# Decoder block with causal linear attention, cross-attention, feed-forward and expert layers

A Trainium2 kernel in raw Bass, and a series of changes to it. Each change is traced through the code, then its result is given.

The kernel runs 32 token tiles through a software pipeline of steps, each of which handles several tiles at different stages: tile K gets its key transposes and denominators, M its numerators and output projection, B its cross-attention, V its values and F its normalised input. PE writes products into four shared PSUM banks and four score banks, ACT and DVE copy or combine them into SBUF, and the Pool engine and DMA queues do the rest. Queries, keys, running key sums and their products live in `arena`, in slots that alternate between groups of four tiles, while buffers such as `rdx` have a single slot. The order between engines, and between dependent instructions of one engine, comes from semaphores whose waits name exact counts per tile or group. Feed-forward and expert phases follow the steps.

## The inputs

The reference program's inputs, by name, type and shape:

~~~text
x: float32 [4, 1024, 256]
ctx_1024: float32 [4, 77, 256]
mask_BxSxS2_ik0: int32 [4, 1024, 77]
L0_attn_qkv_w: float32 [768, 256]
L0_attn_qkv_b: float32 [768]
L0_attn_out_w: float32 [256, 256]
L0_attn_out_b: float32 [256]
L0_xattn_Wq: float32 [256, 256]
L0_xattn_bq: float32 [256]
L0_xattn_Wk: float32 [256, 256]
L0_xattn_bk: float32 [256]
L0_xattn_Wv: float32 [256, 256]
L0_xattn_bv: float32 [256]
L0_xattn_Wo: float32 [256, 256]
L0_xattn_bo: float32 [256]
L0_ffn_index_b: int32 [512]
L0_ffn_index_t: int32 [512]
L0_ffn_sw1: float32 [128, 256]
L0_ffn_sb1: float32 [128]
L0_ffn_sw2: float32 [128, 256]
L0_ffn_sb2: float32 [128]
L0_ffn_sw3: float32 [256, 128]
L0_ffn_sb3: float32 [256]
L0_ffn_s_ln_g: float32 [128]
L0_ffn_s_ln_b: float32 [128]
L0_ffn_sg_w: float32 [1, 256]
L0_ffn_sg_b: float32 [1]
L0_ffn_eg_w: float32 [8, 256]
L0_ffn_eg_b: float32 [8]
L0_ffn_exp_bias: float32 [8]
L0_ffn_ew1: float32 [8, 128, 256]
L0_ffn_eb1: float32 [8, 128]
L0_ffn_ew2: float32 [8, 128, 256]
L0_ffn_eb2: float32 [8, 128]
L0_ffn_ew3: float32 [8, 256, 128]
L0_ffn_eb3: float32 [8, 256]
L0_ffn_sel_ln_g: float32 [128]
L0_ffn_sel_ln_b: float32 [128]
~~~

## The kernel

This version passes the check below. Parts that the changes do not touch are left out, as marked.

~~~python
from collections import namedtuple
from contextlib import ExitStack
import concourse.bass as bass
from concourse import mybir
F32 = mybir.dt.float32
BF16 = mybir.dt.bfloat16
I32 = mybir.dt.int32
U32 = mybir.dt.uint32
ALU = mybir.AluOpType
ACT = mybir.ActivationFunctionType
P = 128
NB, S, D = 4, 1024, 256
TPB = S // P
NT = NB * TPB
CH = D // P
NH, HD = 16, 16
HC = NH // CH
HV = HD + 1
RG = 4
KX = 77
HF = 128
NE = 8
MT = 512 // P
EPS = 1e-6
LN_EPS = 1e-5
FAR = 3e38
LOW = 1e30
XSCALE = 1.0 / 16.0
GT = 4
NG = NT // GT
GW = GT * P
AHEAD = 8
BLOCKS = (2, 3, 0, 1)
NS = NT + 5
def wait(eng, sem, value):
    if value > 0:
        eng.wait_ge(sem, value)
def decoder_block(nc, A):
    ctx = ExitStack()
    with ctx:
        def sb(name, shape, dt=F32):
            return ctx.enter_context(nc.sbuf_tensor(name, shape, dt))
        def sem(name):
            return ctx.enter_context(nc.semaphore(name))
# ... lines 45 to 124 left out
        def kt(slot, ch):
            return arena[:, slot, ch * GW:(ch + 1) * GW]
        def qall(slot, ch):
            return arena[:, slot, (CH + ch) * GW:(CH + ch + 1) * GW]
        def qpar(slot, ch, par):
            k = 2 * CH + 2 * ch + par
            return arena[:, slot, k * GW:(k + 1) * GW]
        def ksum(slot, ch):
            return arena[:, 2, (CH * slot + ch) * GW:(CH * slot + ch + 1) * GW]
        def qkc(slot, ch):
            k = 2 * CH + CH * slot + ch
            return arena[:, 2, k * GW:(k + 1) * GW]
# ... lines 137 to 190 left out
        sbank = [ctx.enter_context(nc.psum_tensor(f"sbank{i}", [P, 512], F32)) for i in range(RG)]
        bank = [ctx.enter_context(nc.psum_tensor(f"bank{i}", [P, 512], F32)) for i in range(4)]
# ... lines 193 to 235 left out
        def tok(t):
            return slice((t % GT) * P, (t % GT + 1) * P)
        def starts(t):
            return t % TPB == 0
        def is_tile(t):
            return 0 <= t < NT
        def updates(t):
            return t - t // TPB
        @block.sync
        def _(sp):
            def load(dst, src, done):
                sp.dma_start(dst, src).then_inc(done, 16)
            def wide(name, n=P):
                return A[name].partition_broadcast(n)
            def chunks(name):
                return A[name].rearrange("(c p) n -> p c n", p=P)
# ... lines 252 to 267 left out
            load(ln_b[:, :], A["ln_b"], w_ffn_in)
            for g in range(3, NG):
                load(x[:, g * GT:(g + 1) * GT, :], x_v[g], x_in[g])
            sp.wait_ge(x1_ready, 1)
            load(we_12[:, :, :, :], A["we_12"].rearrange("e (c p) n -> p e c n", p=P), w_moe_in)
            load(we_3[:, :, :], A["we_3"].rearrange("e p n -> p e n"), w_moe_in)
# ... lines 274 to 280 left out
            for t in range(NT):
                sp.wait_ge(x2_ready, t + 1)
                sp.dma_start(rows_v[t], x[:, t, :]).then_inc(rows_stored[t // GT], 16)
            for g in range(NG):
                sp.wait_ge(out_ready, GT * (g + 1))
                sp.dma_start(out_v[g], x[:, g * GT:(g + 1) * GT, :]).then_inc(out_stored, 16)
            sp.wait_ge(out_stored, 16 * NG)
            sp.wait_ge(scattered, 16 * MT)
        @block.tensor
        def _(pe):
            def transpose(dst, src):
                return pe.transpose(dst, src, ident[:, :])
            def tr_h1(t, dst):
                wait(pe, h1_ready, t + 1)
                for ch in range(CH):
                    mm = transpose(dst[:, ch * P:(ch + 1) * P], h1[:, t % 2, ch * P:(ch + 1) * P])
                mm.then_inc(t1_done, 1)
            def qk_block(g, blk, dst):
                wait(pe, h1t_ready, GT * (g + 1))
                cb = BLOCKS[blk]
                for ch in range(CH):
                    mm = pe.matmul(dst[:, :], w_qkv[:, ch, cb * P:(cb + 1) * P], h1t[:, g % 3, ch, :],
                                   start=(ch == 0), stop=(ch == CH - 1))
                mm.then_inc(qk_done, 1)
            def values(t):
                wait(pe, h1t_ready, t + 1)
                for ch in range(CH):
                    mm = pe.matmul(bank[0][:, 0:D], h1t[:, (t // GT) % 3, ch, tok(t)], w_qkv[:, ch, 2 * D:3 * D],
                                   start=(ch == 0), stop=(ch == CH - 1))
                mm.then_inc(v_done, 1)
            def scores(t):
                slot = (t // GT) % 2
                wait(pe, qk_ready, 4 * (t // GT) + 2)
                wait(pe, qpar_ready, 4 * (t // GT + 1))
                wait(pe, s_masked, 2 * t)
# ... lines 316 to 324 left out
            def from_state(t):
                slot = (t // GT) % 2
                wait(pe, h1t_ready, min(t + 1 + AHEAD + 1, NT))
                wait(pe, x2_ready, t - 2)
                wait(pe, state_ready, 2 * updates(t - 1) + 2)
                for ch in range(CH):
                    for r in range(RG):
                        rows = slice(32 * r, 32 * r + 32)
                        pe.matmul(bank[3][rows, ch * P:(ch + 1) * P],
                                  state[rows, (t - 1) % 3, ch, :, :].rearrange("p s e -> p (s e)"),
                                  qall(slot, ch)[rows, tok(t)], start=(ch == 0), stop=False, skip_group_check=True)
            def numerators(t):
                wait(pe, h1t_ready, min(t + 1 + AHEAD + 1, NT))
                wait(pe, x2_ready, t - 2)
                first = starts(t)
                wait(pe, s_masked, 2 * t + 2)
                wait(pe, s_pooled, 2 * t + 2)
                wait(pe, v_ready, t + 1)
                for ch in range(CH):
                    for par in range(2):
                        for r in range(RG):
                            head = HC * ch + 2 * r + par
                            v_of = vp[:, t % 3, head // 2, 32 * par:32 * par + 32]
                            mm = pe.matmul(bank[3][32 * r:32 * r + 32, ch * P:(ch + 1) * P], v_of,
                                           s_t[:, r, 2 * ch + par, :], start=(first and ch + par == 0),
                                           stop=(ch + par == 2), skip_group_check=True)
                mm.then_inc(num_done, 1)
            def step(pe, i):
                K, M, B, F, V = i, i - 1, i - 3, i + AHEAD, i + 1
                g = i // GT + 1
                if is_tile(M):
                    scores(M)
                if is_tile(B):
                    wait(pe, h2_ready, B + 1)
                    wait(pe, pt_ready, B)
                    for ch in range(CH):
                        mm = transpose(bank[1][:, ch * P:(ch + 1) * P], h2[:, B % 2, ch * P:(ch + 1) * P])
                    mm.then_inc(t2_done, 1)
                if is_tile(F):
                    wait(pe, x2_ready, i - 3)
                    tr_h1(F, bank[3])
                if is_tile(K):
                    wait(pe, qk_ready, 4 * (K // GT) + 2)
                    if is_tile(B):
                        wait(pe, h2t_ready, B + 1)
                    for ch in range(CH):
                        mm = transpose(bank[1][:, ch * P:(ch + 1) * P], kt((K // GT) % 2, ch)[:, tok(K)])
                    mm.then_inc(ktr_done, 1)
                if is_tile(K):
                    wait(pe, qkc_ready, 2 * (K // GT) + 2)
                    wait(pe, rdt_ready, K)
                    for ch in range(CH):
                        mm = pe.matmul(bank[2][:, ch * HC:(ch + 1) * HC], qkc((K // GT) % 2, ch)[:, tok(K)], head8[:, :],
                                       start=(ch == 0), stop=(ch == CH - 1), skip_group_check=True)
                    mm.then_inc(den_done, 1)
                if is_tile(M) and not starts(M):
                    from_state(M)
                if is_tile(V):
                    wait(pe, qk_ready, min(4 * NG, 4 * g + i % GT))
                    wait(pe, x1_ready, i - 1)
                    values(V)
                if is_tile(K) and (K + 1) % TPB:
                    wait(pe, ktok_ready, K + 1)
                    wait(pe, den_ready, K + 1)
                    wait(pe, v_ready, K + 1)
                    for ch in range(CH):
                        for r in range(RG):
                            col = D + ch * 2 * HD
                            v_of = vp[:, K % 3, RG * ch + r, :].rearrange("p (s e) -> p s e", s=2)[:, :, 0:HD]
                            mm = pe.matmul(bank[2][32 * r:32 * r + 32, col:col + 2 * HD],
                                           k_tok[:, K % 2, ch * P + 32 * r:ch * P + 32 * r + 32], v_of,
                                           start=True, stop=True, skip_group_check=True)
                    mm.then_inc(st_done, 1)
                if is_tile(B):
                    if is_tile(K):
                        wait(pe, ktok_ready, K + 1)
                    wait(pe, h2t_ready, B + 1)
                    off = (B // TPB) * KX
                    for ch in range(CH):
                        mm = pe.matmul(bank[1][:, 0:KX], h2t[:, B % 2, ch, :], w_score[:, ch, off:off + KX],
                                       start=(ch == 0), stop=(ch == CH - 1))
                    mm.then_inc(sc_done, 1)
                if g < NG:
                    wait(pe, v_ready, V + 1)
                    qk_block(g, i % GT, bank[0])
                if is_tile(M):
                    numerators(M)
                if is_tile(B):
                    wait(pe, exp_done, B + 1)
                    transpose(bank[1][0:KX, 0:P], prob[:, B % 2, :]).then_inc(ptr_done, 1)
                if is_tile(K):
                    wait(pe, rdx_ready, K + 1)
                    wait(pe, state_ready, 2 * (updates(K) + ((K + 1) % TPB != 0)))
                    for ch in range(CH):
                        mm = transpose(bank[2][:, ch * P:(ch + 1) * P], rdx[:, ch * P:(ch + 1) * P])
                    mm.then_inc(rdt_done, 1)
                if is_tile(M):
                    wait(pe, attn_ready, M + 1)
                    if is_tile(V):
                        wait(pe, v_ready, V + 1)
                    wait(pe, qk_ready, min(4 * NG, 4 * g + i % GT + 1))
                    for ch in range(CH):
                        mm = pe.matmul(bank[0][:, 0:D], attn_t[:, M % 2, ch, :], w_out[:, ch, :],
                                       start=(ch == 0), stop=(ch == CH - 1))
                    mm.then_inc(out_done, 1)
                if is_tile(B):
                    wait(pe, pt_ready, B + 1)
                    if is_tile(M):
                        wait(pe, attn_ready, M + 1)
                    pe.matmul(bank[3][:, 0:D], prob_t[:, B % 2, :], w_value[0:KX, B // TPB, :], start=True, stop=True)\
                        .then_inc(px_done, 1)
            def prep(pe):
                pe.wait_ge(w_x_in, 16 * 7)
                pe.wait_ge(qk_ready, 4)
                for n, (w, out) in enumerate(((w_xk, 0), (w_xv, 2))):
                    for fo in range(CH):
                        for ec in range(CH):
                            mm = pe.matmul(sbank[out + fo][:, 0:NB * KX], w[:, ec, fo * P:(fo + 1) * P],
                                           ctx_t[:, ec, :], start=(ec == 0), stop=(ec == CH - 1))
                        mm.then_inc(prep_pe, 1)
                for eo in range(CH):
                    pe.wait_ge(prep_act, 2)
                    for fc in range(CH):
                        mm = pe.matmul(sbank[eo][:, 0:NB * KX], w_xq[:, fc, eo * P:(eo + 1) * P],
                                       xk_t[:, fc, :], start=(fc == 0), stop=(fc == CH - 1))
                    mm.then_inc(prep_pe, 1)
                pe.wait_ge(prep_act, 4)
                pe.wait_ge(prep_dve, 1)
                for fc in range(CH):
                    mm = pe.matmul(sbank[2][:, 0:NB * KX], bq_wide[:, fc, :], xk_t[:, fc, :],
                                   start=(fc == 0), stop=(fc == CH - 1))
                mm.then_inc(prep_pe, 1)
                for pr in range(2):
                    if pr:
                        pe.wait_ge(prep_act, 5)
                    for i in range(2):
                        bt = 2 * pr + i
                        for fc in range(CH):
                            mm = pe.matmul(sbank[3 - 3 * pr][0:KX, i * D:(i + 1) * D], xv_t[:, fc, bt * KX:(bt + 1) * KX],
                                           w_xo[:, fc, :], start=(fc == 0), stop=(fc == CH - 1))
                    mm.then_inc(prep_pe, 1)
                pe.wait_ge(prep_act, 6)
                pe.wait_ge(prep_dve, 3)
                pe.matmul(sbank[1][:, 0:D], lnb_wide[:, :], w_3[:, :], start=True, stop=False, skip_group_check=True)
                pe.matmul(sbank[1][:, D:2 * D], mean128[:, :], w_3c[:, :], start=False, stop=True,
                          skip_group_check=True).then_inc(prep_pe, 1)
            def ffn(pe, n):
                if n + 1 < NG:
                    G = n + 1
# ... lines 474 to 478 left out
                    mm.then_inc(t3_done, 1)
                if 0 <= n < NG:
                    wait(pe, h3t_ready, 2 * (n + 1))
                    wait(pe, th_ready, n)
                    wait(pe, z_ready, n)
                    for blk in range(2):
                        for ch in range(CH):
                            mm = pe.matmul(sbank[2 + blk][:, :], w_12[:, ch, blk * HF:(blk + 1) * HF], h3t[:, n % 2, ch, :],
                                           start=(ch == 0), stop=(ch == CH - 1))
                        mm.then_inc((x1_done, x12_done)[blk], 1)
                if 0 <= n - 1 < NG:
                    G = n - 1
# ... lines 491 to 504 left out
            pe.wait_ge(w_qkv_in, 16)
            for blk in range(4):
                qk_block(0, blk, sbank[blk])
            values(0)
            for t in range(GT, AHEAD):
# ... lines 510 to 518 left out
            for i in range(NT + 4):
                step(pe, i)
            pe.wait_ge(x1_ready, NT)
            pe.wait_ge(x2_ready, NT)
            pe.wait_ge(rdt_ready, NT)
            pe.wait_ge(s_masked, 2 * NT)
            pe.wait_ge(s_copied, 2 * NT)
            for n in range(-1, NG + 1):
                ffn(pe, n)
            pe.wait_ge(w_moe_in, 16 * 9)
# ... lines 529 to 550 left out
            for i in range(MT + 2):
                if i < MT:
                    pe.wait_ge(sel_ready, i) if i else None
                    for e in range(NE):
                        mm = pe.matmul(sbank[1 + e // 4][:, (e % 4) * P:(e % 4 + 1) * P],
                                       onehot16[:, i, e:e + 1].to_broadcast([P, P]), ident16[:, :],
                                       start=True, stop=True)
                    mm.then_inc(sel_pe, 1)
# ... lines 559 to 582 left out
        def _(act):
            def copy(dst, src):
                return act.activation(dst, src, ACT.Copy)
            def flat(t):
                return t.rearrange("p c n -> p (c n)")
            def norm_h1(t, mean_rstd, rstd):
                wait(act, t1_done, t - 1)
                act.activation(h1[:, t % 2, :], x[:, t, :], ACT.Identity, bias=mean_rstd, scale=rstd)\
                    .then_inc(h1_ready, 1)
            def evict_h1(t, src):
                wait(act, t1_done, t + 1)
                copy(h1t[:, (t // GT) % 3, :, tok(t)], src[:, 0:D].rearrange("p (c n) -> p c n", c=CH))\
                    .then_inc(h1t_ready, 1)
            def parities(g, ch):
                for par in range(2):
                    wait(act, qk_ready, 4 * g + 3 + ch)
                    wait(act, s_done, GT * (g - 1))
                    act.activation(qpar(g % 2, ch, par), qall(g % 2, ch), ACT.Identity, scale=parity[:, par:par + 1])\
                        .then_inc(qpar_ready, 1)
            def step(act, i):
                K, M, B, F = i, i - 1, i - 3, i + AHEAD
                g, blk = i // GT + 1, i % GT
                if is_tile(F):
                    if i == 0:
                        act.wait_ge(first_chain, 12)
                        norm_h1(F, nr_first[:, AHEAD:AHEAD + 1], r_first[:, AHEAD:AHEAD + 1])
                    else:
                        wait(act, nr_ready, i)
                        norm_h1(F, nr[:, i - 1, 0:1], rr[:, i - 1, 0:1])
                if is_tile(M):
                    for r in range(2):
                        wait(act, s_done, M + 1)
                        wait(act, num_done, M)
                        copy(flat(s_t[:, r, :, :]), sbank[r][:, :]).then_inc(s_copied, 1)
                if is_tile(B):
                    wait(act, t2_done, B + 1)
                    wait(act, sc_done, B - 1)
                    copy(flat(h2t[:, B % 2]), bank[1][:, 0:D]).then_inc(h2t_ready, 1)
                if is_tile(F):
                    evict_h1(F, bank[3])
                if is_tile(K):
                    wait(act, ktr_done, K + 1)
                    wait(act, st_done, updates(K - 1))
                    copy(k_tok[:, K % 2, :], bank[1][:, 0:D]).then_inc(ktok_ready, 1)
                    wait(act, rden_ready, K + 1)
                    wait(act, rdt_done, K)
                    copy(rdx[:, :].rearrange("p (h e) -> p h e", e=HD),
                         rden[:, K % 2, :].unsqueeze(2).to_broadcast([P, NH, HD])).then_inc(rdx_ready, 1)
                if is_tile(B):
                    wait(act, nmx_ready, B + 1)
                    wait(act, ptr_done, B - 1)
                    wait(act, rsum_done, B - 1)
                    act.activation(prob[:, B % 2, :], sc[:, B % 2, :], ACT.Exp, bias=nmx[:, B % 2:B % 2 + 1], scale=XSCALE,
                                   accum_out=psum_[:, B % 2:B % 2 + 1]).then_inc(exp_done, 1)
                    wait(act, ptr_done, B + 1)
                    wait(act, px_done, B - 1)
                    copy(prob_t[:, B % 2, :], bank[1][0:KX, 0:P]).then_inc(pt_ready, 1)
                if is_tile(K):
                    wait(act, rdt_done, K + 1)
                    wait(act, attn_ready, K - 1)
                    copy(rden_t[:, K % 2, :], bank[2][:, 0:D]).then_inc(rdt_ready, 1)
                if g < NG and blk >= 2:
                    parities(g, blk - 2)
            def prep(act):
                act.wait_ge(w_x_in, 16 * 7)
                for n, (dst, i) in enumerate(((xk_t, 1), (xv_t, 2))):
                    for fo in range(CH):
                        act.wait_ge(prep_pe, 2 * n + fo + 1)
                        act.activation(dst[:, fo, :], sbank[2 * n + fo][:, 0:NB * KX], ACT.Identity,
                                       bias=b_xqkv[:, i, fo:fo + 1]).then_inc(prep_act, 1)
                for eo in range(CH):
                    act.wait_ge(prep_pe, 5 + eo)
                    copy(w_score[:, eo, :], sbank[eo][:, 0:NB * KX]).then_inc(prep_act, 1)
                act.wait_ge(prep_pe, 7)
                copy(c_score[:, :], sbank[2][:, 0:NB * KX]).then_inc(prep_act, 1)
            def norm_h3(G):
                for j in range(GT):
                    t = GT * G + j
                    s = t + 4
                    wait(act, nr_ready, s + 1)
                    wait(act, t3_done, G)
                    wait(act, x2_ready, t + 1)
                    act.activation(h3[:, j, :], x[:, t, :], ACT.Identity, bias=nr[:, s, 2:3], scale=rr[:, s, 2:3])\
                        .then_inc(h3_ready, 1)
            def ffn(act, n):
                if n + 1 < NG:
                    G = n + 1
                    for ch in range(CH):
                        wait(act, t3_done, G + 1)
                        wait(act, x12_done, G - 1)
                        copy(h3t[:, G % 2, ch, :], sbank[ch][:, :]).then_inc(h3t_ready, 1)
                if n + 2 < NG:
                    norm_h3(n + 2)
                if 0 <= n < NG:
                    wait(act, x1_done, n + 1)
                    wait(act, u_ready, n)
# ... lines 679 to 686 left out
            act.dma_start(iota8[:, :], A["iota8"]).then_inc(consts_in, 16)
            act.dma_start(w_out[:, :, :], A["w_out"].rearrange("(c p) n -> p c n", p=P)).then_inc(w_attn_in, 16)
            act.dma_start(b_out[:, :], A["b_out"].partition_broadcast(P)).then_inc(w_attn_in, 16)
            for h in range(2):
# ... lines 691 to 697 left out
            act.wait_ge(consts_in, 16 * 4)
            parities(0, 0)
            parities(0, 1)
            prep(act)
            for i in range(NT + 4):
                step(act, i)
            norm_h3(0)
            for n in range(-1, NG):
                ffn(act, n)
            act.wait_ge(be3_pe, 1)
            act.activation(we_3[:, :, :], we_3[:, :, :], ACT.Identity, scale=ln_g[:, 1:2]).then_inc(w3e_ready, 1)
            for m in range(MT):
                act.wait_ge(hgt_pe, m + 1)
                copy(flat(hgt[:, m]), bank[m][:, 0:D]).then_inc(hgt_ready, 1)
            act.wait_ge(logit_ready, 1)
            act.activation(e_log[:, :, :], logit[:, :, :], ACT.Exp, scale=-1.0).then_inc(elog_done, 1)
            act.wait_ge(oht_pe, 1)
            copy(flat(onehot_t), sbank[0][0:NE, 0:MT * P]).then_inc(oht_ready, 1)
            act.wait_ge(pair_ready, 1)
            act.activation(pair_e[:, :, :], pair_d[:, :, :], ACT.Exp).then_inc(pair_exp, 1)
            for i in range(MT + 1):
                if i < MT:
                    act.wait_ge(sel_pe, i + 1)
                    for k in range(2):
                        last = copy(sel[:, i, 4 * k:4 * k + 4, :].rearrange("p e t -> p (e t)"), sbank[1 + k][:, :])
                    last.then_inc(sel_ready, 1)
                    act.wait_ge(gx12_pe, i + 1)
                    act.activation(g_th[:, i, :], bank[i][:, 0:HF], ACT.Tanh, scale=0.5).then_inc(gth_done, 1)
                if i >= 1:
                    act.wait_ge(gztr_pe, i)
                    copy(g_znt[:, i - 1, :], sbank[3][:, 0:P]).then_inc(gznt_ready, 1)
        @block.vector
        def _(dve):
            def heads(t):
                return t.rearrange("p (a s e) -> p a s e", s=2, e=HD)
            def qk_evict(n, src):
                g, blk = n // 4, n % 4
                wait(dve, qk_done, n + 1)
                wait(dve, s_done, GT * (g - 1))
                wait(dve, num_done, GT * (g - 2))
                cb = BLOCKS[blk]
                dst = kt(g % 2, blk) if blk < 2 else qall(g % 2, blk - 2)
                dve.tensor_scalar(dst, src[:, :], b_qk[:, cb:cb + 1], EPS, ALU.add, ALU.max).then_inc(qk_ready, 1)
            def v_evict(t):
                wait(dve, v_done, t + 1)
                wait(dve, num_done, t - 2)
                v_of = vp[:, t % 3].rearrange("p a (s e) -> p a s e", s=2)[:, :, :, 0:HD]
                dve.tensor_tensor(v_of, heads(bank[0][:, 0:D]), heads(b_v[:, :]), ALU.add).then_inc(v_ready, 1)
            def sum_keys(g, ch):
                wait(dve, qk_ready, 4 * g + ch + 1)
                wait(dve, ksum_ready, 2 * g + ch - 1)
                wait(dve, qkc_ready, 2 * g - 2)
                before = 0.0 if g % 2 == 0 else ksum((g - 1) % 2, ch)[:, GW - 1:GW]
                dve.tensor_tensor_scan(ksum(g % 2, ch), kt(g % 2, ch), zero1[:, 0:1].to_broadcast([P, GW]), before,
                                       ALU.add, ALU.add).then_inc(ksum_ready, 1)
            def by_queries(g, ch):
                wait(dve, qk_ready, 4 * g + 3 + ch)
                wait(dve, ksum_ready, 2 * g + ch + 1)
                wait(dve, den_done, GT * (g - 1))
                dve.tensor_tensor(qkc(g % 2, ch), ksum(g % 2, ch), qall(g % 2, ch), ALU.mult).then_inc(qkc_ready, 1)
            def new_state(t):
# ... lines 759 to 761 left out
                wait(dve, state_ready, 2 * u)
                added = bank[2][:, D:D + CH * 2 * HD].rearrange("p (c s e) -> p c s e", c=CH, s=2)
                for par in range(2):
                    own = parity[:, par:par + 1]
# ... lines 766 to 772 left out
            def step(dve, i):
                K, M, X1, B, X2, V, L = i, i - 1, i - 2, i - 3, i - 4, i + 1, i + AHEAD + 1
                g = i // GT + 1
                if is_tile(X1):
                    wait(dve, out_done, X1 + 1)
                    wait(dve, x_biased, X1 + 1)
                    dve.tensor_tensor(x[:, X1, :], bank[0][:, 0:D], x[:, X1, :], ALU.add).then_inc(x1_ready, 1)
                norms = []
                if is_tile(L):
# ... lines 782 to 790 left out
                if is_tile(M):
                    for r in range(2, RG):
                        wait(dve, s_done, M + 1)
                        wait(dve, num_done, M)
                        dve.tensor_tensor(s_t[:, r, :, :], sbank[r][:, :].rearrange("p (s q) -> p s q", s=4),
                                          causal[:, :].unsqueeze(1).to_broadcast([P, 4, P]), ALU.mult)\
                            .then_inc(s_masked, 1)
                for k, t in norms:
                    if k == 0:
                        wait(dve, x_in[t // GT], 16)
                    elif k == 1:
                        wait(dve, x1_ready, t + 1)
                    else:
                        wait(dve, x2_ready, t + 1)
                    wait(dve, mv_ready, i)
                    last = dve.bn_stats(stats[:, k, :], x[:, t, :])
                if norms:
                    last.then_inc(stat_done, 1)
                    wait(dve, stat_done, i + 1)
                    for k, t in norms:
                        last = dve.bn_aggr(mv[:, i, k, :], stats[:, k, :])
                    last.then_inc(mv_ready, 1)
                if i % GT == GT - 1 and i // GT < NG:
                    G = i // GT
                    wait(dve, xbias_ready, G - 1)
                    dve.tensor_scalar(xbias[:, G % 2, :, :], xmask[:, GT * G:GT * (G + 1), :], 0, -FAR,
                                      ALU.is_equal, ALU.mult).then_inc(xmask_ready, 1)
                if is_tile(K):
                    wait(dve, den_done, K + 1)
                    wait(dve, rden_ready, K)
                    dve.tensor_scalar(den[:, :], bank[2][:, 0:NH], EPS, None, ALU.max).then_inc(den_ready, 1)
                if is_tile(V):
                    v_evict(V)
                if is_tile(K):
                    wait(dve, den_ready, K + 1)
                    wait(dve, rdx_ready, K - 1)
                    dve.reciprocal(rden[:, K % 2, :], den[:, :]).then_inc(rden_ready, 1)
                if is_tile(B):
                    dve.wait_ge(init_pool, 1)
                    dve.wait_ge(sc_done, B + 1)
                    wait(dve, exp_done, B - 1)
                    dve.wait_ge(xbias_ready, B // GT + 1)
                    dve.tensor_tensor_reduce(sc[:, B % 2, :], bank[1][:, 0:KX], xbias[:, (B // GT) % 2, B % GT, :], 1.0, -LOW,
                                             ALU.add, ALU.max, mx[:, B % 2:B % 2 + 1]).then_inc(max_done, 1)
                if is_tile(K) and (K + 1) % TPB:
                    new_state(K)
                if is_tile(B):
                    wait(dve, max_done, B + 1)
                    dve.tensor_scalar(nmx[:, B % 2:B % 2 + 1], mx[:, B % 2:B % 2 + 1], -XSCALE, None, ALU.mult)\
                        .then_inc(nmx_ready, 1)
                if g < NG:
                    if i % GT in (1, 2):
                        sum_keys(g, i % GT - 1)
                    if i % GT == 3:
                        by_queries(g, 0)
                    qk_evict(4 * g + i % GT, bank[0])
                if is_tile(M):
                    wait(dve, num_done, M + 1)
                    wait(dve, rdt_ready, M + 1)
                    wait(dve, out_done, M - 1)
                    dve.tensor_tensor(attn_t[:, M % 2, :, :].rearrange("p c n -> p (c n)"), bank[3][:, 0:D],
                                      rden_t[:, M % 2, :], ALU.mult).then_inc(attn_ready, 1)
                if is_tile(B):
                    wait(dve, exp_done, B + 1)
                    dve.reciprocal(rsum[:, B % 2:B % 2 + 1], psum_[:, B % 2:B % 2 + 1]).then_inc(rsum_done, 1)
                if g < NG and i % GT == 3:
                    by_queries(g, 1)
            def prep(dve):
                dve.wait_ge(w_x_in, 16 * 7)
                dve.tensor_copy(bq_wide[:, :, :], b_xqkv[:, 0, :].unsqueeze(2).to_broadcast([P, CH, P]))\
                    .then_inc(prep_dve, 1)
                dve.wait_ge(w_ffn_in, 16 * 7)
                dve.tensor_copy(lnb_wide[:, :], ln_b[:, 0:1].to_broadcast([P, P])).then_inc(prep_dve, 1)
                dve.tensor_scalar(hb_1[:, :], b_12[:, 0:1], 0.5, None, ALU.mult)
                dve.tensor_scalar(w_3c[:, :], w_3[:, :], ln_g[:, 0:1], None, ALU.mult).then_inc(prep_dve, 1)
                for pr in range(2):
                    dve.wait_ge(prep_pe, 8 + pr)
                    for i in range(2):
                        last = dve.tensor_tensor(w_value[:, 2 * pr + i, :], sbank[3 - 3 * pr][0:KX, i * D:(i + 1) * D],
                                                 b_xo[:, :], ALU.add)
                    last.then_inc(prep_dve, 1)
                dve.wait_ge(prep_pe, 10)
                dve.tensor_tensor(y_bias[:, :], sbank[1][:, 0:D], b_3[:, :], ALU.add)
                dve.tensor_tensor(w_3c[:, :], w_3c[:, :], sbank[1][:, D:2 * D], ALU.subtract).then_inc(prep_dve, 1)
            def y_evict(G):
                for j in range(GT):
                    t = GT * G + j
                    wait(dve, y_done, t + 2 - t % 2)
                    wait(dve, zr_ready, G + 1)
                    wait(dve, x2_biased, G + 1)
                    dve.scalar_tensor_tensor(out=x[:, t, :], in0=bank[1 + j // 2][:, (j % 2) * D:(j % 2 + 1) * D],
                                             scalar=z_r[:, G % 2, j:j + 1], in1=x[:, t, :], op0=ALU.mult, op1=ALU.add)\
                        .then_inc(out_ready, 1)
            def ffn(dve, n):
                if 0 <= n - 2:
                    y_evict(n - 2)
                if 0 <= n < NG:
                    wait(dve, th_ready, n + 1)
                    dve.scalar_tensor_tensor(out=hx, in0=th, scalar=1.0, in1=hx, op0=ALU.add, op1=ALU.mult)\
# ... lines 890 to 895 left out
                if 0 <= n - 1 < NG:
                    G = n - 1
# ... lines 898 to 905 left out
            def first_stats_of(lo, hi):
                for t in range(lo, hi):
                    dve.wait_ge(x_in[t // GT], 16)
                    dve.bn_stats(first_stats[:, t, :], x[:, t, :]).then_inc(first_stat, 1)
                for t in range(lo, hi):
                    dve.wait_ge(first_stat, t + 1)
                    dve.bn_aggr(mv_first[:, t, :], first_stats[:, t, :]).then_inc(mv_first_ready, 1)
# ... lines 913 to 918 left out
            for n in range(4):
                qk_evict(n, sbank[n])
            v_evict(0)
            for ch in range(CH):
                sum_keys(0, ch)
            for ch in range(CH):
                by_queries(0, ch)
            first_stats_of(AHEAD, AHEAD + 1)
            dve.wait_ge(consts_in, 16 * 4)
            dve.wait_ge(ident_in, 16)
            dve.tensor_copy(ident16[:, :], ident[:, :]).then_inc(init_dve, 1)
            dve.tensor_copy(head8[:, :], own_wide[:, :].rearrange("p (h v) -> p h v", h=HC)[:, :, HD])\
                .then_inc(init_dve, 1)
            prep(dve)
            dve.wait_ge(mask_in[0], 16)
            dve.wait_ge(mask_in[1], 16)
            for i in range(NT + 4):
                step(dve, i)
            for n in range(NG + 2):
                ffn(dve, n)
            dve.wait_ge(w_moe_in, 16 * 9)
            dve.scalar_tensor_tensor(out=idx_f[:, :], in0=idx_b[:, :], scalar=float(S), in1=idx_t[:, :],
                                     op0=ALU.mult, op1=ALU.add).then_inc(idx_ready, 1)
            dve.tensor_copy(lnb_cols[:, :, :].rearrange("p a b -> p (a b)")[:, 0:NE * NE:NE + 1],
                            ln_b[:, 1:2].to_broadcast([P, NE])).then_inc(cols_ready, 1)
            dve.wait_ge(idx_ready, 1)
            dve.tensor_copy(idx_u[:, :], idx_f[:, :]).then_inc(idx_ready, 1)
# ... lines 946 to 960 left out
            logits = sbank[0][:, 0:MT * 16].rearrange("p (m n) -> p m n", m=MT)[:, :, 0:NE + 1]
            dve.tensor_tensor(logit[:, :, :], logits, b_gate[:, :].unsqueeze(1).to_broadcast([P, MT, NE + 1]),
                              ALU.add).then_inc(logit_ready, 1)
            links = [0]
            def then_wait(ins, n=1):
                links[0] += n
                ins.then_inc(gate_chain, n)
                dve.wait_ge(gate_chain, links[0])
# ... lines 969 to 971 left out
            then_wait(dve.tensor_tensor(pick[:, :, :], score[:, :, 0:NE],
                                        b_pick[:, :].unsqueeze(1).to_broadcast([P, MT, NE]), ALU.add))
            for m in range(MT):
                last = dve.max(best[:, m, :], pick[:, m, :])
# ... lines 976 to 987 left out
            then_wait(dve.tensor_reduce(pair_max[:, :], pair[:, :, :], mybir.AxisListType.X, ALU.max))
            dve.tensor_tensor(pair_d[:, :, :], pair[:, :, :], pair_max[:, :].unsqueeze(2).to_broadcast([P, MT, 2]),
                              ALU.subtract).then_inc(pair_ready, 1)
            for i in range(MT + 3):
# ... lines 992 to 1001 left out
                if i == 0:
# ... lines 1003 to 1005 left out
                    then_wait(dve.tensor_tensor(mix[:, :, :], pair_e[:, :, :],
                                                pair_r[:, :].unsqueeze(2).to_broadcast([P, MT, 2]), ALU.mult))
                    dve.wait_ge(out_stored, 16 * NG)
                    for m in range(MT):
                        dve.wait_ge(gathered_out[m], 16)
# ... lines 1011 to 1047 left out
        def _(pool):
# ... lines 1049 to 1063 left out
            def step(pool, i):
# ... lines 1065 to 1079 left out
                if is_tile(X1):
                    wait(pool, t2_done, X1 - 1)
                    wait(pool, x1_ready, X1 + 1)
                    pool.tensor_scalar(h2[:, X1 % 2, :], x[:, X1, :], nm[:, i, 1:2], rr[:, i, 1:2], ALU.add, ALU.mult)\
                        .then_inc(h2_ready, 1)
# ... lines 1085 to 1087 left out
                if i % GT == GT - 1 and i // GT < NG:
                    G = i // GT
# ... lines 1090 to 1096 left out
            def ffn(pool, n):
# ... lines 1098 to 1103 left out
                if 0 <= n - 1 < NG:
                    G = n - 1
# ... lines 1106 to 1136 left out
            pool.tensor_tensor(g_rstd[:, :], g_var[:, :], neg_half[:, 0:MT], ALU.pow).then_inc(grstd_ready, 1)
            pool.wait_ge(out_stored, 16 * NG)
            for m in range(MT):
                pool.indirect_dma_start(out=g_of[:, m, :], out_offset=None, in_=A["out"],
# ... lines 1141 to 1152 left out
def kernel(**inputs):
# ... lines 1154 to 1160 left out
    arrays = {
# ... lines 1162 to 1194 left out
        "iota8": np.tile(np.arange(NE, dtype=np.float32), (P, 1)),
# ... lines 1196 to 1198 left out
    A = {k: nc.dram_tensor(f"in_{k}", v.shape, mybir.dt.from_np(v.dtype), kind="ExternalInput").ap()
         for k, v in arrays.items()}
    A["rows"] = nc.dram_tensor("rows", (NB * S, 2 * D), F32, kind="Internal").ap()
    A["out"] = nc.dram_tensor("out_0", (NB * S, D), F32, kind="ExternalOutput").ap()
# ... lines 1203 to 1206 left out
~~~

## The check

Each version is built for the chip and then run in the instruction-level simulator with its race detector on. The run must end, and the outputs must be finite and agree with the reference within bounds. A version can fail by a data race (a PSUM bank conflict among them), a semaphore race, a deadlock, NaN or inf, wrong values, a read of memory that it has not written, or a refusal by the build. The simulator fills memory that was never written with NaN and refuses most reads of bytes that still belong to an earlier tile.

## Change 1, to the kernel above

~~~diff
--- before.py
+++ after.py
@@ -363,6 +363,9 @@
                 if is_tile(F):
                     wait(pe, x2_ready, i - 3)
                     tr_h1(F, bank[3])
+                if g < NG:
+                    wait(pe, x1_ready, i - 1)
+                    qk_block(g, i % GT, bank[0])
                 if is_tile(K):
                     wait(pe, qk_ready, 4 * (K // GT) + 2)
                     if is_tile(B):
@@ -380,7 +383,7 @@
                 if is_tile(M) and not starts(M):
                     from_state(M)
                 if is_tile(V):
-                    wait(pe, qk_ready, min(4 * NG, 4 * g + i % GT))
+                    wait(pe, qk_ready, min(4 * NG, 4 * g + i % GT + 1))
                     wait(pe, x1_ready, i - 1)
                     values(V)
                 if is_tile(K) and (K + 1) % TPB:
@@ -404,14 +407,19 @@
                         mm = pe.matmul(bank[1][:, 0:KX], h2t[:, B % 2, ch, :], w_score[:, ch, off:off + KX],
                                        start=(ch == 0), stop=(ch == CH - 1))
                     mm.then_inc(sc_done, 1)
-                if g < NG:
-                    wait(pe, v_ready, V + 1)
-                    qk_block(g, i % GT, bank[0])
                 if is_tile(M):
                     numerators(M)
                 if is_tile(B):
                     wait(pe, exp_done, B + 1)
                     transpose(bank[1][0:KX, 0:P], prob[:, B % 2, :]).then_inc(ptr_done, 1)
+                if is_tile(M):
+                    wait(pe, attn_ready, M + 1)
+                    if is_tile(V):
+                        wait(pe, v_ready, V + 1)
+                    for ch in range(CH):
+                        mm = pe.matmul(bank[0][:, 0:D], attn_t[:, M % 2, ch, :], w_out[:, ch, :],
+                                       start=(ch == 0), stop=(ch == CH - 1))
+                    mm.then_inc(out_done, 1)
                 if is_tile(K):
                     wait(pe, rdx_ready, K + 1)
                     wait(pe, state_ready, 2 * (updates(K) + ((K + 1) % TPB != 0)))
@@ -638,11 +646,13 @@
                     wait(act, px_done, B - 1)
                     copy(prob_t[:, B % 2, :], bank[1][0:KX, 0:P]).then_inc(pt_ready, 1)
                 if is_tile(K):
+                    wait(act, rden_ready, K + 1)
+                    wait(act, rdt_done, K)
+                    copy(rdx[:, :].rearrange("p (h e) -> p h e", e=HD),
+                         rden[:, K % 2, :].unsqueeze(2).to_broadcast([P, NH, HD])).then_inc(rdx_ready, 1)
                     wait(act, rdt_done, K + 1)
                     wait(act, attn_ready, K - 1)
                     copy(rden_t[:, K % 2, :], bank[2][:, 0:D]).then_inc(rdt_ready, 1)
-                if g < NG and blk >= 2:
-                    parities(g, blk - 2)
             def prep(act):
                 act.wait_ge(w_x_in, 16 * 7)
                 for n, (dst, i) in enumerate(((xk_t, 1), (xv_t, 2))):
@@ -815,6 +825,8 @@
                     wait(dve, xbias_ready, G - 1)
                     dve.tensor_scalar(xbias[:, G % 2, :, :], xmask[:, GT * G:GT * (G + 1), :], 0, -FAR,
                                       ALU.is_equal, ALU.mult).then_inc(xmask_ready, 1)
+                if g < NG:
+                    qk_evict(4 * g + i % GT, bank[0])
                 if is_tile(K):
                     wait(dve, den_done, K + 1)
                     wait(dve, rden_ready, K)
@@ -838,12 +850,6 @@
                     wait(dve, max_done, B + 1)
                     dve.tensor_scalar(nmx[:, B % 2:B % 2 + 1], mx[:, B % 2:B % 2 + 1], -XSCALE, None, ALU.mult)\
                         .then_inc(nmx_ready, 1)
-                if g < NG:
-                    if i % GT in (1, 2):
-                        sum_keys(g, i % GT - 1)
-                    if i % GT == 3:
-                        by_queries(g, 0)
-                    qk_evict(4 * g + i % GT, bank[0])
                 if is_tile(M):
                     wait(dve, num_done, M + 1)
                     wait(dve, rdt_ready, M + 1)
@@ -853,8 +859,12 @@
                 if is_tile(B):
                     wait(dve, exp_done, B + 1)
                     dve.reciprocal(rsum[:, B % 2:B % 2 + 1], psum_[:, B % 2:B % 2 + 1]).then_inc(rsum_done, 1)
-                if g < NG and i % GT == 3:
-                    by_queries(g, 1)
+                if g < NG:
+                    if i % GT in (1, 2):
+                        sum_keys(g, i % GT - 1)
+                    if i % GT == 3:
+                        for ch in range(CH):
+                            by_queries(g, ch)
             def prep(dve):
                 dve.wait_ge(w_x_in, 16 * 7)
                 dve.tensor_copy(bq_wide[:, :, :], b_xqkv[:, 0, :].unsqueeze(2).to_broadcast([P, CH, P]))\
~~~

The change issues qk_block and qk_evict earlier in the step, adds an output projection and an rdx copy, moves sum_keys and by_queries to the end, and drops parities from the ACT step. Two things are to be checked: whether qpar_ready reaches the value scores waits for in every group, and whether each wait on out_done matches the projection it guards.

The printed calls `parities(0, 0)` and `parities(0, 1)` raise `qpar_ready` by 2 each, to 4, and the step calls `parities` no more. `scores(t)` waits for `4 * (t // GT + 1)`: 4 for tiles 0 to 3, 8 for tile 4. PE would stand at `scores(4)` in step 5 for good.

From step 1 PE issues two projections per M, and each raises `out_done`. For tile 0, `wait(dve, out_done, X1 + 1)` asks for 1, so in step 2 DVE can read `bank[0]` while the second projection writes it.

Step 0 breaks earlier. ACT copies `rdx` behind `k_tok` and again ahead of `rden_t`, and B = -3 puts nothing between. The second copy waits for `rden_ready` at 1, already met for the first, and `rdt_done` at 0 is not issued. Only issue order separates the two writes of `rdx`: a race. Their values agree, but `rdx_ready` now gains 2 per step, so PE's wait for 2 in step 1 no longer covers tile 1's copy.

Verdict: it fails with a data race.

Result: the version failed with a data race.

~~~text
RaceCondition: Single-core race (core 0)
WRITE(rdx) without proper synchronization with prior op WRITE(rdx) which is Activation instruction #38, but this WRITE is only synchronized with Activation instructions through #35.
Prior Instruction I-4118 : ACT Activation wait:S[dve_rden]>=1 out=[dt.float32@rdx_set:[[256, 128], [1, 256]]] in=[dt.float32@rden_set:[[32, 128], [1, 16], [0, 16]], 0, 1, 0] func=ActivationFunctionType.Copy  update:S[act_rdx]++1
Current Instruction I-4120 : ACT Activation wait:S[dve_rden]>=1 out=[dt.float32@rdx_set:[[256, 128], [1, 256]]] in=[dt.float32@rden_set:[[32, 128], [1, 16], [0, 16]], 0, 1, 0] func=ActivationFunctionType.Copy  update:S[act_rdx]++1
~~~

## Change 2, to the kernel above

~~~diff
--- before.py
+++ after.py
@@ -638,6 +638,10 @@
                     wait(act, px_done, B - 1)
                     copy(prob_t[:, B % 2, :], bank[1][0:KX, 0:P]).then_inc(pt_ready, 1)
                 if is_tile(K):
+                    wait(act, rden_ready, K + 1)
+                    wait(act, rdt_done, K)
+                    copy(rdx[:, :].rearrange("p (h e) -> p h e", e=HD),
+                         rden[:, K % 2, :].unsqueeze(2).to_broadcast([P, NH, HD])).then_inc(rdx_ready, 1)
                     wait(act, rdt_done, K + 1)
                     wait(act, attn_ready, K - 1)
                     copy(rden_t[:, K % 2, :], bank[2][:, 0:D]).then_inc(rdt_ready, 1)
@@ -853,8 +857,12 @@
                 if is_tile(B):
                     wait(dve, exp_done, B + 1)
                     dve.reciprocal(rsum[:, B % 2:B % 2 + 1], psum_[:, B % 2:B % 2 + 1]).then_inc(rsum_done, 1)
-                if g < NG and i % GT == 3:
-                    by_queries(g, 1)
+                if g < NG:
+                    if i % GT in (1, 2):
+                        sum_keys(g, i % GT - 1)
+                    if i % GT == 3:
+                        for ch in range(CH):
+                            by_queries(g, ch)
             def prep(dve):
                 dve.wait_ge(w_x_in, 16 * 7)
                 dve.tensor_copy(bq_wide[:, :, :], b_xqkv[:, 0, :].unsqueeze(2).to_broadcast([P, CH, P]))\
~~~

The change adds a copy into rdx before the rden_t copy in the ACT step, and adds sum_keys and both by_queries calls at the end of the DVE step in place of by_queries(g, 1). Two things are to be checked: whether rdx_ready at K + 1 orders every write of rdx before its transposes, and whether ksum_ready and qkc_ready match their waiters' counts.

ACT step K now copies into `rdx` twice, behind `k_tok` and ahead of `rden_t`, and each copy raises `rdx_ready`. In step 0, B = -3 is no tile, so the copies follow each other. The second waits for `rden_ready` at 1, which the first already saw; `rdt_done` at 0 is not issued. Nothing makes the second write of `rdx` wait for the first to complete, so they race. Both read `rden[:, 0, :]`, so that overlap alone would leave a chip's values right. The count may not: `rdx_ready` stands at 2 after step 0, and PE's wait for 2 in step 1 misses tile 1's copy.

`sum_keys(1, 0)` runs twice in DVE step 1, and `by_queries(1, 0)` twice in step 3. `qkc_ready` goes from 2 to the 4 that step 4's denominators want with `by_queries(1, 1)` still to come. That fault is met second: DVE's repeated scan lies behind `wait(dve, rdt_ready, M + 1)`, which ACT raises after both `rdx` copies.

Verdict: it fails with a data race.

Result: the version failed with a data race.

~~~text
RaceCondition: Single-core race (core 0)
WRITE(rdx) without proper synchronization with prior op WRITE(rdx) which is Activation instruction #38, but this WRITE is only synchronized with Activation instructions through #35.
Prior Instruction I-3994 : ACT Activation wait:S[dve_rden]>=1 out=[dt.float32@rdx_set:[[256, 128], [1, 256]]] in=[dt.float32@rden_set:[[32, 128], [1, 16], [0, 16]], 0, 1, 0] func=ActivationFunctionType.Copy  update:S[act_rdx]++1
Current Instruction I-3996 : ACT Activation wait:S[dve_rden]>=1 out=[dt.float32@rdx_set:[[256, 128], [1, 256]]] in=[dt.float32@rden_set:[[32, 128], [1, 16], [0, 16]], 0, 1, 0] func=ActivationFunctionType.Copy  update:S[act_rdx]++1
~~~

## Change 3, to the kernel above

~~~diff
--- before.py
+++ after.py
@@ -624,10 +624,6 @@
                     wait(act, ktr_done, K + 1)
                     wait(act, st_done, updates(K - 1))
                     copy(k_tok[:, K % 2, :], bank[1][:, 0:D]).then_inc(ktok_ready, 1)
-                    wait(act, rden_ready, K + 1)
-                    wait(act, rdt_done, K)
-                    copy(rdx[:, :].rearrange("p (h e) -> p h e", e=HD),
-                         rden[:, K % 2, :].unsqueeze(2).to_broadcast([P, NH, HD])).then_inc(rdx_ready, 1)
                 if is_tile(B):
                     wait(act, nmx_ready, B + 1)
                     wait(act, ptr_done, B - 1)
@@ -638,6 +634,10 @@
                     wait(act, px_done, B - 1)
                     copy(prob_t[:, B % 2, :], bank[1][0:KX, 0:P]).then_inc(pt_ready, 1)
                 if is_tile(K):
+                    wait(act, rden_ready, K + 1)
+                    wait(act, rdt_done, K)
+                    copy(rdx[:, :].rearrange("p (h e) -> p h e", e=HD),
+                         rden[:, K % 2, :].unsqueeze(2).to_broadcast([P, NH, HD])).then_inc(rdx_ready, 1)
                     wait(act, rdt_done, K + 1)
                     wait(act, attn_ready, K - 1)
                     copy(rden_t[:, K % 2, :], bank[2][:, 0:D]).then_inc(rdt_ready, 1)
@@ -853,8 +853,12 @@
                 if is_tile(B):
                     wait(dve, exp_done, B + 1)
                     dve.reciprocal(rsum[:, B % 2:B % 2 + 1], psum_[:, B % 2:B % 2 + 1]).then_inc(rsum_done, 1)
-                if g < NG and i % GT == 3:
-                    by_queries(g, 1)
+                if g < NG:
+                    if i % GT in (1, 2):
+                        sum_keys(g, i % GT - 1)
+                    if i % GT == 3:
+                        for ch in range(CH):
+                            by_queries(g, ch)
             def prep(dve):
                 dve.wait_ge(w_x_in, 16 * 7)
                 dve.tensor_copy(bq_wide[:, :, :], b_xqkv[:, 0, :].unsqueeze(2).to_broadcast([P, CH, P]))\
~~~

The change moves the rdx copy in the ACT step behind the prob_t copy, and puts sum_keys and both by_queries calls at the end of the DVE step, where by_queries(g, 1) stood. Two things are to be checked: whether every wait now ahead of the rdx copy can be met without it, and whether ksum_ready and qkc_ready count what their waiters assume.

Ahead of the `rdx` copy ACT now waits for `nmx_ready` and `ptr_done` at B + 1. PE issues the `sc_done` product and the `prob` transpose ahead of its `rdx` transposes, and DVE's `reciprocal` wants `rdx_ready` only at K - 1. No wait there needs this step's copy.

On DVE the early calls remain, so step 1 runs `sum_keys(1, 0)` on both sides of `qk_evict`. The prologue leaves `ksum_ready` at 2. Both calls wait for 2 + 0 - 1 = 1 and for `qk_ready` at 5, all met before the first scan; `qkc_ready` at 0 is not issued. Both write `ksum(1, 0)` in `arena`, and no wait between covers the first write: a race. The Trainium skill ("VectorE: DVE Perf Modes") calls the drain between DVE operations a start-to-start gap, not a data fence.

These two scans write equal sums, but the counts could harm a chip. In steps 3, 7 and so on `by_queries(g, 0)` runs twice, so `qkc_ready` passes the 14 that step 24's denominators want before `by_queries(6, 1)` writes.

Verdict: it fails with a data race.

Result: the version failed with a data race.

~~~text
RaceCondition: Single-core race (core 0)
WRITE(arena) without proper synchronization with prior op WRITE(arena) which is DVE instruction #58, but this WRITE is only synchronized with DVE instructions through #54.
Prior Instruction I-5349 : DVE TensorScalarPtr wait:S[dve_ksum]>=1 out=[dt.float32@arena_set+9216:[[12288, 128], [1, 512]]] in=[dt.float32@arena_set+4096:[[12288, 128], [1, 512]], dt.float32@arena_set+8703:[[12288, 128], [1, 1]], dt.float32@zero1_set:[[1, 128], [0, 512]]] op0=AluOpType.add reverse0=False op1=AluOpType.add reverse1=False apply_transpose=False is_tensor_scalar_addr=False is_scalar_tensor_tensor=True is_tensor_tensor_scan=True negate_second_output=False  update:S[dve_ksum]++1
[cut]
~~~

## Change 4, to the kernel above

~~~diff
--- before.py
+++ after.py
@@ -380,7 +380,6 @@
                 if is_tile(M) and not starts(M):
                     from_state(M)
                 if is_tile(V):
-                    wait(pe, qk_ready, min(4 * NG, 4 * g + i % GT))
                     wait(pe, x1_ready, i - 1)
                     values(V)
                 if is_tile(K) and (K + 1) % TPB:
@@ -624,10 +623,6 @@
                     wait(act, ktr_done, K + 1)
                     wait(act, st_done, updates(K - 1))
                     copy(k_tok[:, K % 2, :], bank[1][:, 0:D]).then_inc(ktok_ready, 1)
-                    wait(act, rden_ready, K + 1)
-                    wait(act, rdt_done, K)
-                    copy(rdx[:, :].rearrange("p (h e) -> p h e", e=HD),
-                         rden[:, K % 2, :].unsqueeze(2).to_broadcast([P, NH, HD])).then_inc(rdx_ready, 1)
                 if is_tile(B):
                     wait(act, nmx_ready, B + 1)
                     wait(act, ptr_done, B - 1)
@@ -638,6 +633,10 @@
                     wait(act, px_done, B - 1)
                     copy(prob_t[:, B % 2, :], bank[1][0:KX, 0:P]).then_inc(pt_ready, 1)
                 if is_tile(K):
+                    wait(act, rden_ready, K + 1)
+                    wait(act, rdt_done, K)
+                    copy(rdx[:, :].rearrange("p (h e) -> p h e", e=HD),
+                         rden[:, K % 2, :].unsqueeze(2).to_broadcast([P, NH, HD])).then_inc(rdx_ready, 1)
                     wait(act, rdt_done, K + 1)
                     wait(act, attn_ready, K - 1)
                     copy(rden_t[:, K % 2, :], bank[2][:, 0:D]).then_inc(rdt_ready, 1)
@@ -839,10 +838,6 @@
                     dve.tensor_scalar(nmx[:, B % 2:B % 2 + 1], mx[:, B % 2:B % 2 + 1], -XSCALE, None, ALU.mult)\
                         .then_inc(nmx_ready, 1)
                 if g < NG:
-                    if i % GT in (1, 2):
-                        sum_keys(g, i % GT - 1)
-                    if i % GT == 3:
-                        by_queries(g, 0)
                     qk_evict(4 * g + i % GT, bank[0])
                 if is_tile(M):
                     wait(dve, num_done, M + 1)
@@ -853,8 +848,12 @@
                 if is_tile(B):
                     wait(dve, exp_done, B + 1)
                     dve.reciprocal(rsum[:, B % 2:B % 2 + 1], psum_[:, B % 2:B % 2 + 1]).then_inc(rsum_done, 1)
-                if g < NG and i % GT == 3:
-                    by_queries(g, 1)
+                if g < NG:
+                    if i % GT in (1, 2):
+                        sum_keys(g, i % GT - 1)
+                    if i % GT == 3:
+                        for ch in range(CH):
+                            by_queries(g, ch)
             def prep(dve):
                 dve.wait_ge(w_x_in, 16 * 7)
                 dve.tensor_copy(bq_wide[:, :, :], b_xqkv[:, 0, :].unsqueeze(2).to_broadcast([P, CH, P]))\
~~~

The change drops the qk_ready wait before values, moves the rdx copy behind the prob_t copy, and moves sum_keys and by_queries to the end of the DVE step. Two things are to be checked: whether in every step qk_evict has finished reading bank[0] before values writes it, and whether every wait now ahead of the rdx copy can be met without it.

In step 0, M = -1 gives no projection, so PE's last write of `bank[0]` is `qk_block(1, 0, bank[0])`, and DVE's `qk_evict(4, bank[0])` reads it. In step 1 `values(2)` writes the bank again. The DVE counts that PE's printed waits name in between are `state_ready` at 2, `qk_ready` at 2 and `qkc_ready` at 2; all come from work ahead of `qk_evict(4, ...)` on DVE. `x1_ready` at 0 is not issued. The deleted wait named `qk_ready` at 4 * 1 + 1 = 5, the count this evict raises. From step 2 on, the preceding step's projection has waited for that count; step 1 has no such cover. PE's write and DVE's read of `bank[0]` are unordered, a collision that the Trainium skill ("PSUM — Partial Sum Buffer") says hardware does not arbitrate.

The waits ahead of the `rdx` copy, `nmx_ready` and `ptr_done` at B + 1, rest on PE work issued ahead of the `rdx` transposes, so that place holds. The bank decides.

Verdict: it fails with a data race.

Result: the version failed with a data race.

~~~text
PsumBankConflict: PSUM bank conflict (core 0): PE WRITE(bank0) and the earlier DVE READ(bank0) both use PSUM bank 4, partitions 0-31, and nothing orders them: the earlier instruction is DVE instruction #48 and engine PE is only synchronized with DVE instructions through #47. Two engines may not access one 2048-byte PSUM bank within the same 32-partition quadrant at the same time, reads included and whether or not their bytes overlap (here partitions 0-127 on DVE and 0-127 on PE): the bank is one single-ported RAM per partition and the hardware does not arbitrate. On trn2 the NEFF runs to completion and NRT reports TRAINIUM_NC_ERROR_TYPE_PSUM_COLLISION (NRT_EXEC_COMPLETED_WITH_ERR, code 1004), a colliding read can return corrupted data and a colliding Activation or DVE write is mostly dropped; measured for every pairing of a PE write, an Activation read or write and a DVE read or write in one block, clean across quadrants and across banks. Order the two with a semaphore wait, or put them on different banks. (neuron-cc's scheduler fences such pairs, in a pass concourse does not run; Tile serializes the accesses to each PSUM bank.)
[cut]
~~~

## Change 5, to the kernel above

~~~diff
--- before.py
+++ after.py
@@ -380,7 +380,6 @@
                 if is_tile(M) and not starts(M):
                     from_state(M)
                 if is_tile(V):
-                    wait(pe, qk_ready, min(4 * NG, 4 * g + i % GT))
                     wait(pe, x1_ready, i - 1)
                     values(V)
                 if is_tile(K) and (K + 1) % TPB:
@@ -638,6 +637,10 @@
                     wait(act, px_done, B - 1)
                     copy(prob_t[:, B % 2, :], bank[1][0:KX, 0:P]).then_inc(pt_ready, 1)
                 if is_tile(K):
+                    wait(act, rden_ready, K + 1)
+                    wait(act, rdt_done, K)
+                    copy(rdx[:, :].rearrange("p (h e) -> p h e", e=HD),
+                         rden[:, K % 2, :].unsqueeze(2).to_broadcast([P, NH, HD])).then_inc(rdx_ready, 1)
                     wait(act, rdt_done, K + 1)
                     wait(act, attn_ready, K - 1)
                     copy(rden_t[:, K % 2, :], bank[2][:, 0:D]).then_inc(rdt_ready, 1)
@@ -839,10 +842,6 @@
                     dve.tensor_scalar(nmx[:, B % 2:B % 2 + 1], mx[:, B % 2:B % 2 + 1], -XSCALE, None, ALU.mult)\
                         .then_inc(nmx_ready, 1)
                 if g < NG:
-                    if i % GT in (1, 2):
-                        sum_keys(g, i % GT - 1)
-                    if i % GT == 3:
-                        by_queries(g, 0)
                     qk_evict(4 * g + i % GT, bank[0])
                 if is_tile(M):
                     wait(dve, num_done, M + 1)
@@ -853,8 +852,12 @@
                 if is_tile(B):
                     wait(dve, exp_done, B + 1)
                     dve.reciprocal(rsum[:, B % 2:B % 2 + 1], psum_[:, B % 2:B % 2 + 1]).then_inc(rsum_done, 1)
-                if g < NG and i % GT == 3:
-                    by_queries(g, 1)
+                if g < NG:
+                    if i % GT in (1, 2):
+                        sum_keys(g, i % GT - 1)
+                    if i % GT == 3:
+                        for ch in range(CH):
+                            by_queries(g, ch)
             def prep(dve):
                 dve.wait_ge(w_x_in, 16 * 7)
                 dve.tensor_copy(bq_wide[:, :, :], b_xqkv[:, 0, :].unsqueeze(2).to_broadcast([P, CH, P]))\
~~~

The change drops the qk_ready wait before values, adds a copy into rdx before the rden_t copy, and moves sum_keys and by_queries to the end of the DVE step. Two things are to be checked: whether rdx_ready at K + 1 orders every write of rdx before its transposes, and whether in every step qk_evict has read bank[0] before values writes it.

For each K, ACT has a copy into `rdx` behind `k_tok` and another ahead of `rden_t`; each raises `rdx_ready`, while PE waits for only K + 1. Step 0 has no B tile, so no instruction lies between the copies. `rden_ready` at 1 has already released the first and holds nothing back for the second, and `rdt_done` at 0 is not issued. The second write of `rdx` is not ordered behind the first one's completion: a race. The two carry the same values; the chip can be harmed by the count, since step 0 leaves 2 and PE's wait for 2 in step 1 passes without tile 1's copy.

`qk_evict(4, bank[0])` reads in step 0, which has no projection, and `values(2)` writes `bank[0]` in step 1. Without the wait for `qk_ready` at 5 no printed wait orders them, a second fault. It is met later: PE reaches `values(2)` past `wait(pe, rdt_ready, K)` at 1, and ACT raises that count behind both step-0 copies of `rdx`.

Verdict: it fails with a data race.

Result: the version failed with a data race.

~~~text
RaceCondition: Single-core race (core 0)
WRITE(rdx) without proper synchronization with prior op WRITE(rdx) which is Activation instruction #38, but this WRITE is only synchronized with Activation instructions through #35.
Prior Instruction I-3963 : ACT Activation wait:S[dve_rden]>=1 out=[dt.float32@rdx_set:[[256, 128], [1, 256]]] in=[dt.float32@rden_set:[[32, 128], [1, 16], [0, 16]], 0, 1, 0] func=ActivationFunctionType.Copy  update:S[act_rdx]++1
Current Instruction I-3965 : ACT Activation wait:S[dve_rden]>=1 out=[dt.float32@rdx_set:[[256, 128], [1, 256]]] in=[dt.float32@rden_set:[[32, 128], [1, 16], [0, 16]], 0, 1, 0] func=ActivationFunctionType.Copy  update:S[act_rdx]++1
~~~

## Change 6, to the kernel above

~~~diff
--- before.py
+++ after.py
@@ -624,10 +624,6 @@
                     wait(act, ktr_done, K + 1)
                     wait(act, st_done, updates(K - 1))
                     copy(k_tok[:, K % 2, :], bank[1][:, 0:D]).then_inc(ktok_ready, 1)
-                    wait(act, rden_ready, K + 1)
-                    wait(act, rdt_done, K)
-                    copy(rdx[:, :].rearrange("p (h e) -> p h e", e=HD),
-                         rden[:, K % 2, :].unsqueeze(2).to_broadcast([P, NH, HD])).then_inc(rdx_ready, 1)
                 if is_tile(B):
                     wait(act, nmx_ready, B + 1)
                     wait(act, ptr_done, B - 1)
@@ -638,6 +634,10 @@
                     wait(act, px_done, B - 1)
                     copy(prob_t[:, B % 2, :], bank[1][0:KX, 0:P]).then_inc(pt_ready, 1)
                 if is_tile(K):
+                    wait(act, rden_ready, K + 1)
+                    wait(act, rdt_done, K)
+                    copy(rdx[:, :].rearrange("p (h e) -> p h e", e=HD),
+                         rden[:, K % 2, :].unsqueeze(2).to_broadcast([P, NH, HD])).then_inc(rdx_ready, 1)
                     wait(act, rdt_done, K + 1)
                     wait(act, attn_ready, K - 1)
                     copy(rden_t[:, K % 2, :], bank[2][:, 0:D]).then_inc(rdt_ready, 1)
@@ -839,10 +839,6 @@
                     dve.tensor_scalar(nmx[:, B % 2:B % 2 + 1], mx[:, B % 2:B % 2 + 1], -XSCALE, None, ALU.mult)\
                         .then_inc(nmx_ready, 1)
                 if g < NG:
-                    if i % GT in (1, 2):
-                        sum_keys(g, i % GT - 1)
-                    if i % GT == 3:
-                        by_queries(g, 0)
                     qk_evict(4 * g + i % GT, bank[0])
                 if is_tile(M):
                     wait(dve, num_done, M + 1)
@@ -853,8 +849,12 @@
                 if is_tile(B):
                     wait(dve, exp_done, B + 1)
                     dve.reciprocal(rsum[:, B % 2:B % 2 + 1], psum_[:, B % 2:B % 2 + 1]).then_inc(rsum_done, 1)
-                if g < NG and i % GT == 3:
-                    by_queries(g, 1)
+                if g < NG:
+                    if i % GT in (1, 2):
+                        sum_keys(g, i % GT - 1)
+                    if i % GT == 3:
+                        for ch in range(CH):
+                            by_queries(g, ch)
             def prep(dve):
                 dve.wait_ge(w_x_in, 16 * 7)
                 dve.tensor_copy(bq_wide[:, :, :], b_xqkv[:, 0, :].unsqueeze(2).to_broadcast([P, CH, P]))\
~~~

The change moves the rdx copy in the ACT step behind the prob_t copy, and moves sum_keys and by_queries to the end of the DVE step, behind qk_evict. Two things are to be checked: whether every wait now ahead of the rdx copy can be met without it, and whether ksum and qkc are complete before their next readers and free before each rewrite.

In step 3, K = 3 and B = 0, so ACT waits for `nmx_ready` at 1 and `ptr_done` at 1 ahead of the `rdx` copy. PE issues the `sc_done` product and the `prob` transpose ahead of `wait(pe, rdx_ready, K + 1)`, and DVE's `reciprocal` wants `rdx_ready` at K - 1 only. The B - 1 counts belong to earlier steps. None needs this step's copy, which keeps `rden_ready` at K + 1 and `rdt_done` at K, so its source is written and its target free.

For group 1 the scans end steps 1 and 2 behind `qk_ready` at 5 and 6, taking `ksum_ready` from 2 to 4. Both products end step 3 behind `qk_ready` at 7 and 8 and `ksum_ready` at 3 and 4. They take `qkc_ready` from 2 to 4, the count step 4's denominators want. `sum_keys` waits for `ksum_ready` at 2g + ch - 1, the same chunk's scan of group g - 1, whose last column it may carry; before a rewrite it also waits for `qkc_ready` at 2g - 2, all products of group g - 2, and `by_queries` for `den_done` at 4(g - 1), that group's denominators. Each call runs once per group, so every count keeps its meaning.

Verdict: it passes the check.

Result: the version passed the check.
